# A change to a kernel

A Trainium2 kernel in Tile. Each change is traced through the code before it is run; then its result is given, and at the end why.

## The inputs

From the reference program:

~~~python
kernel_name = 'mk_decoder_preln_d2_seqx_r8_2ca469'
~~~

The reference program's inputs, by name, type and shape:

~~~text
x: float32 [8, 256, 256]
ctx_2048: float32 [8, 64, 256]
mask_BxSx4224_bf0: bool [8, 256, 528]
L0_attn_wq: float32 [256, 256]
L0_attn_bq: float32 [256]
L0_attn_wk: float32 [256, 256]
L0_attn_bk: float32 [256]
L0_attn_wv: float32 [256, 256]
L0_attn_bv: float32 [256]
L0_attn_wo: float32 [256, 256]
L0_attn_bo: float32 [256]
L0_xattn_wq: float32 [256, 256]
L0_xattn_wk: float32 [256, 256]
L0_xattn_wv: float32 [256, 256]
L0_xattn_wo: float32 [256, 256]
L0_ffn_router_weight: float32 [8, 256]
L0_ffn_w_in: float32 [8, 1024, 256]
L0_ffn_w_out: float32 [8, 256, 512]
L0_ffn_bias: float32 [256]
L1_attn_Wq: float32 [16, 256, 16]
L1_attn_bq: float32 [16, 16]
L1_attn_Wk: float32 [4, 256, 16]
L1_attn_bk: float32 [4, 16]
L1_attn_Wv: float32 [4, 256, 16]
L1_attn_bv: float32 [4, 16]
L1_xattn_Wq: float32 [256, 256]
L1_xattn_bq: float32 [256]
L1_xattn_Wkv: float32 [256, 512]
L1_xattn_bkv: float32 [512]
L1_xattn_Wp: float32 [256, 256]
L1_xattn_bp: float32 [256]
L1_ffn_w_router: float32 [256, 16]
L1_ffn_we1: float32 [16, 256, 128]
L1_ffn_we3: float32 [16, 256, 128]
L1_ffn_we2: float32 [16, 128, 256]
L1_ffn_ws1: float32 [256, 512]
L1_ffn_ws3: float32 [256, 512]
L1_ffn_ws2: float32 [512, 256]
~~~

## The kernel

This version passes the check below. Parts that the changes do not touch are left out, as marked.

~~~python
from contextlib import ExitStack
import numpy as np
import concourse.bass as bass
import concourse.tile as tile
from concourse import mybir
from concourse._compat import with_exitstack
from concourse.masks import make_causal_mask, make_identity
F32 = mybir.dt.float32
F32R = mybir.dt.float32r
BF16 = mybir.dt.bfloat16
F16 = mybir.dt.float16
U32 = mybir.dt.uint32
I32 = mybir.dt.int32
U16 = mybir.dt.uint16
U8 = mybir.dt.uint8
AF = mybir.ActivationFunctionType
ALU = mybir.AluOpType
AX = mybir.AxisListType
PSUM = bass.MemoryType.PSUM
DRAM = bass.MemoryType.DRAM
P = 128
B, S, D = 8, 256, 256
M = 64
H, HD = 16, 16
GQ = 4
G = 4
GT = B * S // G
NT = GT // P
BG = B // G
KD = D // P
E0, K0, H0 = 8, 2, 512
E1, K1, H1, HS1 = 16, 4, 128, 512
EPS = 1e-5
MASKED = -1e30
ROUND = 1.5 * 2.0**23
TWO_1024 = float(np.array([1024, 1024], np.float16).view(np.float32)[0])
LN255 = float(np.log(255.0))
LN_UP = float(np.log(16384.0))
PAIRS = ((0, 0), (0, 1), (1, 0))
VP = 3 * HD + 1
@with_exitstack
def decoder(ctx: ExitStack, tc: tile.TileContext, t: dict, out: bass.AP):
    nc = tc.nc
    const = ctx.enter_context(tc.tile_pool(name="const", bufs=1))
    raws = ctx.enter_context(tc.tile_pool(name="weights", bufs=2))
    xp = ctx.enter_context(tc.tile_pool(name="resid", bufs=1))
    shared = ctx.enter_context(tc.tile_pool(name="shared", bufs=2))
    small = ctx.enter_context(tc.tile_pool(name="small", bufs=4))
    dram_rows = ctx.enter_context(tc.tile_pool(name="rows", bufs=1, space=DRAM))
    dram = ctx.enter_context(tc.tile_pool(name="scratch", bufs=2, space=DRAM))
    split_pool = ctx.enter_context(ExitStack())
    ws = [None]
    def open_pool(phase, name, bufs, **where):
        return phase.enter_context(
            tc.tile_pool(name=name, bufs=bufs, reuse_waits="tile", **where)
        )
    def open_split(name, bufs):
        ws[0] = open_pool(split_pool, f"split_{name}", bufs)
# ... lines 59 to 61 left out
    def open_psum(phase, name, same=(), **banks):
        of_tag.clear()
        for tag, bufs in banks.items():
            psum[tag] = open_pool(phase, f"ps_{tag}_{name}", bufs, space=PSUM)
        of_tag.update({tag: "mm" for tag in same})
    def in_psum(tag, shape, name, dtype=F32):
        tag = of_tag.get(tag, tag)
        return psum[tag].tile(shape, dtype, tag=tag, name=name)
    def bank(tag):
        return psum["sc"].tile([P, 512], F32, tag="sc", name=f"sc_{tag}")
    def turned(shape, name, dtype=F32):
        return in_psum("tp", shape, name, dtype)
    def product(shape, name):
        return in_psum("mm", shape, name)
    flip = [0]
    def evacuate(dst, src):
        flip[0] ^= 1
        if flip[0]:
            nc.vector.tensor_copy(dst, src)
        else:
            nc.scalar.copy(dst, src)
# ... lines 83 to 85 left out
    for g in range(G):
        xg = xp.tile([P, NT, D], F32, tag=f"x{g}", name=f"x{g}")
        nc.sync.dma_start(xg, x_tok[g])
        xs.append(xg)
    def load_rows(dst, src):
        n = src.shape[-1]
        view = dst.rearrange("p (k n) -> p k n", n=n)
        nc.sync.dma_start(view, src.rearrange("(k p) n -> p k n", p=P))
        return view
    def load_row(name, src):
        row = const.tile([P, src.shape[-1]], F32, tag=name, name=name)
        nc.sync.dma_start(row, src.partition_broadcast(P))
        return row
    def load_cols(name, src):
        cols = const.tile(list(src.shape), F32, tag=name, name=name)
        nc.sync.dma_start(cols, src)
        return cols
    def high(dst, src, scale=1.0, bias=None):
        if bias is not None:
            nc.scalar.activation(dst, src, AF.Identity, bias=bias, scale=float(scale))
        elif scale != 1.0:
            nc.scalar.mul(dst, src, float(scale))
        else:
            nc.scalar.copy(dst, src)
    def low(dst, src, h, scale=1.0, bias=None):
        h = h.bitcast(F32)
        if bias is not None:
            assert scale == 1.0
            nc.vector.scalar_tensor_tensor(dst, src, bias, h, ALU.add, ALU.subtract)
        elif scale != 1.0:
            nc.vector.scalar_tensor_tensor(dst, src, float(scale), h, ALU.mult, ALU.subtract)
        else:
            nc.vector.tensor_tensor(dst, src, h, ALU.subtract)
    def load_split(name, src, scale=1.0):
        n = src.shape[-1]
        raw = raws.tile([P, KD, n], F32, tag="raw", name=f"raw_{name}", bufs=2)
        nc.sync.dma_start(raw, src.rearrange("(k p) n -> p k n", p=P))
        h = ws[0].tile([P, KD, n], F32R, tag="ws", name=f"{name}_h")
        l = ws[0].tile([P, KD, n], F32R, tag="ws", name=f"{name}_l")
        high(h, raw, scale)
        low(l, raw, h, scale)
        return h, l
# ... lines 128 to 135 left out
    ident = const.tile([P, P], F32, tag="ident", name="ident")
    make_identity(nc, ident)
    causal = raws.tile([P, P], F32, tag="raw", name="causal", bufs=2)
    make_causal_mask(nc, causal, MASKED)
    ident4 = const.tile([P, 4, P], BF16, tag="ident4", name="ident4")
    nc.gpsimd.tensor_copy(ident4, ident.unsqueeze(1).to_broadcast([P, 4, P]))
    ident_bf = ident4[:, 0]
    causal4 = const.tile([P, 4, P], BF16, tag="causal4", name="causal4")
    nc.gpsimd.tensor_copy(causal4, causal.unsqueeze(1).to_broadcast([P, 4, P]))
    causal_bf = causal4[:, 0]
    ones = const.tile([P, P], BF16, tag="ones", name="ones")
    nc.vector.memset(ones, 1.0)
    one_row = const.tile([1, P], F32R, tag="one_row", name="one_row")
    nc.vector.memset(one_row.bitcast(F32), 1.0)
    earlier = const.tile([P, P], BF16, tag="earlier", name="earlier")
    nc.vector.tensor_scalar(earlier, causal, MASKED / 2, None, ALU.is_le)
    blank = const.tile([P, 2, D + 2 * K1], F32, tag="blank", name="blank")
    nc.vector.memset(blank[:, :, D:], 64.0)
    nc.gpsimd.memset(blank[:, :, :D], 0.0)
    minus_half = const.tile([P, NT], F32, tag="minus_half", name="minus_half")
    nc.gpsimd.memset(minus_half, -0.5)
    pos_i = const.tile([P, S], I32, tag="pos_i", name="pos_i")
    nc.gpsimd.iota(pos_i, pattern=[[1, S]], base=0, channel_multiplier=0)
    pos = const.tile([P, S], F32, tag="pos", name="pos")
    nc.vector.tensor_copy(pos, pos_i)
    def load_context(pool, name):
        kv = pool.tile([M, B, D], F32, tag="ctx_kv", name=f"ctx_kv_{name}", bufs=1)
        nc.sync.dma_start(kv, t["ctx"].rearrange("b m d -> m b d"))
        ct = pool.tile([P, KD, B * M], F32, tag="ctx_t", name=f"ctx_t_{name}", bufs=1)
        for k in range(KD):
            tp = turned([P, B, M], f"ctx_t_{name}{k}")
            for b in range(B):
                nc.tensor.transpose(tp[:, b, :], kv[:, b, k * P : (k + 1) * P], ident[:M, :M])
            evacuate(ct[:, k, :], tp.rearrange("p b m -> p (b m)"))
        return kv, ct
    SOON = 200
    def norm_pairs(first, n_tiles, name, rows=None, on_pool=False, bank="tp"):
# ... lines 173 to 175 left out
        stats = small.tile([P, NT, 6], F32, tag="stats", name=f"stats_{name}")
        mv = small.tile([P, NT, 2], F32, tag="mv", name=f"mv_{name}")
# ... lines 178 to 180 left out
        rstd = small.tile([P, NT], F32, tag="rstd", name=f"rstd_{name}")
        some = slice(0, n_tiles)
        with tc.high_priority(offset=SOON):
            nc.gpsimd.tensor_scalar(rstd[:, some], mv[:, some, 1], EPS, None, ALU.add)
            nc.gpsimd.tensor_tensor(rstd[:, some], rstd[:, some], minus_half[:, some], ALU.pow)
            if on_pool:
                shift = small.tile([P, NT], F32, tag="nshift", name=f"nshift_{name}")
                nc.gpsimd.tensor_tensor(shift[:, some], mv[:, some, 0], rstd[:, some], ALU.mult)
                nc.gpsimd.tensor_scalar(shift[:, some], shift[:, some], -1.0, None, ALU.mult)
        for n in range(0, n_tiles, 2):
            if rows is None:
                xn = shared.tile([P, 2, D], F32, tag="xn", name=f"xn_{name}{n}")
# ... lines 193 to 210 left out
    def normalised2(first, n_tiles, name, pool, bufs=2, on_pool=False):
        shape = [P, KD, n_tiles * P]
        xh = pool.tile(shape, F32R, tag="xh", name=f"xh_{name}{first}", bufs=bufs)
        xl = pool.tile(shape, F32R, tag="xl", name=f"xl_{name}{first}", bufs=bufs)
        for n, tp in norm_pairs(first, n_tiles, name, None, on_pool):
            cols = slice(n * P, (n + 2) * P)
            high(xh[:, :, cols], tp)
            low(xl[:, :, cols], tp, xh[:, :, cols])
        return xh, xl
    def products2(ps, terms, row=None):
        for i in range(2 if row else 0):
            nc.tensor.matmul(ps, one_row, row[i], start=(i == 0), stop=False)
        n = 0
        for lhs, rhs in terms:
            for a, b in PAIRS:
                n += 1
                nc.tensor.matmul(
                    ps, lhs[a], rhs[b], start=(n == 1 and not row), stop=(n == 3 * len(terms))
                )
    def project2(ps, lhs, rhs, lcols, rcols, ks=range(KD), row=None):
        products2(
            ps,
            [([a[:, k, lcols] for a in lhs], [b[:, k, rcols] for b in rhs]) for k in ks],
            row,
        )
    def add_row(g, row):
        for n in range(NT):
            nc.gpsimd.tensor_tensor(xs[g][:, n, :], xs[g][:, n, :], row, ALU.add)
    def per_head(ap):
        return ap.unsqueeze(2).to_broadcast([P, H, HD])
    def tile_cols(n):
        return slice(n * P, (n + 1) * P)
    def advance(stream):
        if stream is not None:
            next(stream, None)
    def finish_stream(stream):
        if stream is not None:
            for _ in stream:
                pass
    STACKED = ((0, 0, 0, 1, 1, 2), (0, 1, 2, 0, 1, 0))
    ALIBI_ROW = 6 * HD
    RING = 3
    def stacked(st, parts, heads, b, which):
        rows = parts.rearrange("c (d h) s -> (c d) h s", h=heads)
        at = 0
        while at < 6:
            first = STACKED[which][at]
            n = 1
            while at + n < 6 and STACKED[which][at + n] == first + n:
                n += 1
            nc.sync.dma_start(
                st[at * HD : (at + n) * HD, :heads, :],
                rows[first * HD : (first + n) * HD, :, b * S : (b + 1) * S],
            )
            at += n
    def split_heads(work, name, g, x2, w2, bias, chunks, rows, q):
        scr = dram.tile([3, chunks * rows, GT], BF16, tag=f"scr_{q}", name=f"scr{q}_{name}{g}")
        for c in range(chunks):
            ps = product([P, GT], f"qk{q}_{name}{g}{c}")
            project2(ps[:rows], w2, x2, slice(c * rows, (c + 1) * rows), slice(None))
            three = work.tile([P, 3, GT], BF16, tag="three", name=f"three{q}_{name}{g}{c}", bufs=2)
            f = work.tile([P, GT], F32, tag="qkf", name=f"qkf{q}_{name}{g}{c}", bufs=2)
# ... lines 273 to 278 left out
            nc.gpsimd.tensor_tensor(p[2], f, p[1], ALU.subtract)
            nc.sync.dma_start(
                scr[:, c * rows : (c + 1) * rows, :].rearrange("i r s -> r i s"), three[:rows]
            )
            yield
        return scr
    def split_values(work, name, g, x2, w2, row, heads):
        v = work.tile([P, NT, heads, VP], BF16, tag="v3", name=f"v3_{name}{g}", bufs=3)
        nc.gpsimd.memset(v[:, :, :, VP - 1 :], 1.0)
        n_ch = heads * HD
        per = min(NT, GT // n_ch)
        for n in range(0, NT, per):
# ... lines 291 to 293 left out
            f = work.tile([P, per, heads, HD], F32, tag="vf", name=f"vf_{name}{g}{n}", bufs=2)
# ... lines 295 to 305 left out
    def attention(name, work, ring, top_row, ahead, kv_head, finish, each_slot=None):
        HU = 4
        NU = H // HU
        qk, values, nms, es, ets, os = {}, {}, {}, {}, {}, {}
        def prepare(g):
            x = yield from ahead(g, qk)
            values[g] = x
        def load(s):
            g, b = divmod(s, BG)
            while g not in qk:
                wanted[0] = max(wanted[0], g)
                next(every)
            scr_q, scr_k, k_heads = qk[g]
            stacked(ring[s % RING][0], scr_q, H, b, 0)
            stacked(ring[s % RING][1], scr_k, k_heads, b, 1)
        def maxima(s, c):
            tag = f"{name}{s}{c}"
            qst, kst = ring[s % RING]
            if c == 0:
                nms[s] = work.tile([P, 2, H], F32, tag="nm", name=f"nm_{tag}", bufs=3)
            nm = nms[s]
            def head(ps, h, qi, first):
                nc.tensor.matmul(
                    ps, qst[:top_row, h, qi * P : (qi + 1) * P],
                    kst[:top_row, kv_head(h), : (qi + 1) * P], start=first, stop=False,
                )
# ... lines 332 to 345 left out
        def shift(s):
            tag = f"{name}{s}"
            nm = nms.pop(s)
            parts = work.tile([P, 2, 2, H], BF16, tag="nmp", name=f"nmp_{tag}", bufs=2)
# ... lines 350 to 358 left out
            rows = work.tile([2 * H, 2, P], BF16, tag="nmr", name=f"nmr_{tag}", bufs=2)
            nc.scalar.copy(rows, tp)
            nc.sync.dma_start(
                ring[s % RING][0][top_row : top_row + 2], rows.rearrange("r q t -> r (q t)")
            )
        def weights(s, c):
            tag = f"{name}{s}{c}"
            qst, kst = ring[s % RING]
            e = work.tile([P, 3, 512], F32, tag="e", name=f"e_{tag}", bufs=2)
            def head(ps, h, ki, first):
                nc.tensor.matmul(
                    ps, kst[: top_row + 2, kv_head(h), ki * P : (ki + 1) * P],
                    qst[: top_row + 2, h, ki * P :], start=first, stop=False,
                )
# ... lines 373 to 385 left out
            et = work.tile([P, 2, 3, 512], F16, tag="et", name=f"et_{tag}", bufs=3)
# ... lines 387 to 390 left out
        def outputs(s, c):
# ... lines 392 to 408 left out
            if c == 0:
                os[s] = work.tile([P, 2, H, HD], F32, tag="o", name=f"o_{tag}", bufs=2)
            a = work.tile([P, 2, HU, VP], F32, tag="avs", name=f"avs_{tag}", bufs=2)
            nc.scalar.copy(a, av)
            rz = small.tile([P, 2, HU], F32, tag="rz8", name=f"rz_{tag}")
# ... lines 414 to 421 left out
        def all_prepared():
            for g in range(G):
                while wanted[0] < g:
                    yield
                yield from prepare(g)
# ... lines 427 to 430 left out
        LAG = NU + 2
        AHEAD = 3
        def of(i):
            return units[i] if 0 <= i < len(units) else None
        for i in range(len(units) + LAG + 3):
            wanted[0] = max(wanted[0], (i + AHEAD) // (BG * NU) + 1)
            if u := of(i):
                maxima(*u)
                if u[1] == NU - 1:
                    with tc.high_priority(offset=SOON):
                        shift(u[0])
            if u := of(i - LAG):
                weights(*u)
            advance(every)
            if i % NU == LAG % NU and 2 <= (i + NU - LAG % NU) // NU < B:
                load((i + NU - LAG % NU) // NU)
            if u := of(i - LAG - 1):
                outputs(*u)
            if (u := of(i - LAG - 2)) and u[1] == NU - 1:
                o = os.pop(u[0])
                for qi in range(2):
# ... lines 452 to 454 left out
    def turned_parts(name, o):
        flat = o.rearrange("p h d -> p (h d)")
        tp = turned([P, KD, P], f"tpo_{name}")
        for k in range(KD):
            nc.tensor.transpose(tp[:, k, :], flat[:, tile_cols(k)], ident)
        ot = [
            shared.tile([P, KD, P], F32R, tag=f"ot{i}", name=f"ot{i}_{name}") for i in range(2)
        ]
        high(ot[0], tp)
        low(ot[1], tp, ot[0])
        return ot
    T = B * S
    TS = 2 * P
    PLACE = 2.0**-22
    class Moe:
        def __init__(self, name, experts, k):
            self.name, self.experts, self.k = name, experts, k
            self.steps = (T * k + experts * (TS - 1)) // TS
            self.region = T + TS
            self.width = D + 2 * k
            self.rows = experts * self.region + TS
            self.x = dram_rows.tile([self.rows, self.width], F32, tag=f"x_{name}", name=f"x_{name}")
            self.y = dram_rows.tile([T * k, D], F32, tag=f"y_{name}", name=f"y_{name}")
            self.scattered = []
            self.gathered = []
            self.blank(slice(experts * self.region, self.rows))
        def blank(self, rows):
            return nc.sync.dma_start(
                self.x[rows, :].rearrange("(p i) w -> p i w", p=P), blank[:, :, : self.width]
            )
    def after(instruction, others):
        for o in others:
            tc.add_manual_dep(
                instruction.ins, o.ins.name,
                mybir.DependencyInfo(mybir.DependencyClass.Sync, mybir.DependencyReason.DATA),
                reason="rows in DRAM",
            )
    def scatter(group, members, dst, rows, src, limit):
        r = nc.gpsimd.indirect_dma_start(
            out=dst, out_offset=bass.IndirectOffsetOnAxis(ap=rows, axis=0),
            in_=src, in_offset=None, bounds_check=limit - 1, oob_is_err=False,
        )
        disjoint(group, r)
        members.append(r)
    def disjoint(group, r):
        tc.declare_no_dep(r.ins, group=group, reason="each row has one writer")
        tc.add_to_no_dep_group(group, r.ins)
    moe0, moe1 = Moe("f0", E0, K0), Moe("f1", E1, K1)
    NS = S // P
    class Router:
        def __init__(self, m, pool, weights, each=None, on_pool=False, bank="tp"):
            self.m, self.pool, self.weights = m, pool, weights
            self.each, self.on_pool, self.bank = each, on_pool, bank
            self.top = const.tile([P, T // P, 8], F32, tag="top", name=f"top_{m.name}")
            self.cum = None
            k = m.k
            shape = [P, T // P, k]
            dest = pool.tile(shape, I32, tag="dest_i", name=f"dest_i_{m.name}", bufs=1)
            nc.gpsimd.iota(dest, pattern=[[P * k, T // P], [1, k]], base=0, channel_multiplier=k)
            self.dest = pool.tile(shape, F32, tag="dest", name=f"dest_{m.name}", bufs=1)
            nc.vector.tensor_scalar(self.dest, dest, PLACE, None, ALU.mult)
        def sequence(self, s):
            m, pool = self.m, self.pool
            e, k, tag = m.experts, m.k, f"{m.name}_{s}"
            rows = pool.tile([P, NS, m.width], F32, tag="rows", name=f"rows_{tag}", bufs=4)
            xt = pool.tile([P, KD, S], F32, tag="rxt", name=f"rxt_{tag}", bufs=1)
            for _, tp in norm_pairs(s * NS, NS, f"r{m.name}", rows, self.on_pool, self.bank):
                nc.scalar.copy(xt, tp)
            nc.gpsimd.tensor_copy(rows[:, :, D + k :], self.dest[:, s * NS : (s + 1) * NS])
            yield
            lg = in_psum("rt", [P, NS, e], f"r_{tag}")
            for n in range(NS):
                for c in range(KD):
                    nc.tensor.matmul(
                        lg[:, n, :], xt[:, c, tile_cols(n)], self.weights[:, c, :],
                        start=(c == 0), stop=(c == KD - 1),
                    )
            logits = small.tile([P, NS, e], F32, tag=f"logits{e}", name=f"logits_{tag}")
            nc.vector.tensor_copy(logits, lg)
            yield
            index = small.tile([P, NS, 8], U32, tag="index", name=f"index_{tag}")
            for n in range(NS):
                top = self.top[:, s * NS + n, :]
                nc.vector.max(top, logits[:, n, :])
                nc.vector.max_index(index[:, n, :], top, logits[:, n, :])
            at = rows[:, :, D : D + k]
            nc.vector.tensor_copy(at, index[:, :, :k])
            hot = pool.tile([P, NS, k, e], F32, tag="hot", name=f"hot_{tag}")
            for n in range(NS):
                nc.vector.tensor_tensor(
                    hot[:, n], pos[:, :e].unsqueeze(1).to_broadcast([P, k, e]),
                    at[:, n].unsqueeze(2).to_broadcast([P, k, e]), ALU.is_equal,
                )
            sent = pool.tile([P, NS, e], BF16, tag="sent", name=f"sent_{tag}")
            with nc.allow_low_precision("small whole numbers"):
                nc.vector.tensor_reduce(sent, hot.rearrange("p n k e -> p n e k"), AX.X, ALU.add)
            cum = pool.tile([P, NS + 1, e], BF16, tag="cum", name=f"cum_{tag}")
            if self.cum is None:
                nc.vector.memset(cum[:, 0], 0.0)
            else:
                nc.vector.tensor_copy(cum[:, 0], self.cum[:, NS])
            self.cum = cum
            for n in range(NS):
                nc.vector.tensor_tensor(cum[:, n + 1], cum[:, n], sent[:, n], ALU.add)
            yield
            before = in_psum("rt", [P, NS, e], f"before_{tag}")
            flat = before.rearrange("p n e -> p (n e)")
            nc.tensor.matmul(
                flat, earlier, sent.rearrange("p n e -> p (n e)"), start=True, stop=False
            )
            nc.tensor.matmul(
                flat, ones, cum[:, :NS].rearrange("p n e -> p (n e)"), start=False, stop=True
            )
            place = pool.tile([P, NS, e], F32, tag="place", name=f"place_{tag}")
            nc.vector.scalar_tensor_tensor(
                place, pos[:, :e].unsqueeze(1).to_broadcast([P, NS, e]), float(m.region), before,
                ALU.mult, ALU.add,
            )
            nc.vector.tensor_tensor(
                hot, hot, place.unsqueeze(2).to_broadcast([P, NS, k, e]), ALU.mult
            )
            slot = pool.tile([P, NS, k], F32, tag="slot", name=f"slot_{tag}")
            nc.vector.tensor_reduce(slot, hot, AX.X, ALU.add)
            slot_i = pool.tile([P, NS, k], I32, tag="slot_i", name=f"slot_i_{tag}")
            nc.vector.tensor_copy(slot_i, slot)
            for n in range(NS):
                for j in range(k):
                    scatter(
                        f"to_{m.name}", m.scattered, m.x,
                        slot_i[:, n, j : j + 1].bitcast(U32), rows[:, n], m.rows,
                    )
                    yield
            if self.each:
                self.each(s, xt)
        def gates(self, scale):
            k, name = self.m.k, self.m.name
            shape = [P, T // P, k]
            w = const.tile(shape, F32, tag=f"w_{name}", name=f"w_{name}")
            nc.vector.tensor_tensor(
                w, self.top[:, :, :k], self.top[:, :, 0:1].to_broadcast(shape), ALU.subtract
            )
            last = nc.scalar.activation(w, w, AF.Exp)
            warm = const.tile([P, 1], F32, tag="warm", name=f"warm_{name}")
            after(nc.scalar.activation(warm, minus_half[:, :1], AF.Silu), [last])
            z = const.tile([P, T // P, 1], F32, tag=f"z_{name}", name=f"z_{name}")
            nc.vector.tensor_reduce(z.rearrange("p n o -> p (n o)"), w, AX.X, ALU.add)
            nc.vector.reciprocal(z, z)
            if scale != 1.0:
                nc.vector.tensor_scalar(z, z, scale, None, ALU.mult)
            nc.vector.tensor_tensor(w, w, z.to_broadcast(shape), ALU.mult)
            return w
    def steps_of(router):
        m, pool = router.m, router.pool
        e, n = m.experts, m.steps
        total = in_psum("rt", [P, e], f"total_{m.name}")
        nc.tensor.matmul(total, ones, router.cum[:, NS], start=True, stop=True)
        table = const.tile([P, 3, n], I32, tag=f"table_{m.name}", name=f"table_{m.name}")
        ends = pool.tile([P, e], F32, tag="ends", name=f"ends_{m.name}", bufs=1)
        nc.vector.scalar_tensor_tensor(
            ends, pos[:, :e], float(m.region), total, ALU.mult, ALU.add
        )
        nc.vector.tensor_copy(table[:, 2, :e], ends)
        full = pool.tile([P, e], F32, tag="full", name=f"full_{m.name}", bufs=1)
        nc.vector.tensor_scalar(full, total, TS / 2 - 0.5, 1.0 / TS, ALU.add, ALU.mult)
        nc.vector.tensor_scalar(full, full, ROUND, ROUND, ALU.add, ALU.subtract)
        nc.vector.tensor_scalar(full, full, 1.0, None, ALU.max)
        until = [pool.tile([P, e], F32, tag=f"until{i}", name=f"until{i}_{m.name}", bufs=1) for i in range(2)]
        nc.vector.tensor_copy(until[0], full)
        by = 1
        while by < e:
            nc.vector.tensor_copy(until[1][:, :by], until[0][:, :by])
            nc.vector.tensor_tensor(
                until[1][:, by:], until[0][:, by:], until[0][:, : e - by], ALU.add
            )
            until.reverse()
            by *= 2
        past = pool.tile([P, n, e], F32, tag="past", name=f"past_{m.name}", bufs=1)
        shape = [P, n, e]
        nc.vector.tensor_tensor(
            past, until[0].unsqueeze(1).to_broadcast(shape),
            pos[:, :n].unsqueeze(2).to_broadcast(shape), ALU.is_le,
        )
        which = const.tile([P, n], F32, tag=f"which_{m.name}", name=f"which_{m.name}")
        nc.vector.tensor_reduce(which, past, AX.X, ALU.add)
        nc.vector.tensor_tensor(past, past, full.unsqueeze(1).to_broadcast(shape), ALU.mult)
        first = pool.tile([P, n], F32, tag="first", name=f"first_{m.name}", bufs=1)
        nc.vector.tensor_reduce(first, past, AX.X, ALU.add)
        nc.vector.tensor_tensor(first, pos[:, :n], first, ALU.subtract)
        nc.vector.tensor_scalar(first, first, float(TS), None, ALU.mult)
        nc.vector.scalar_tensor_tensor(first, which, float(m.region), first, ALU.mult, ALU.add)
        nc.vector.tensor_scalar(first, first, float(e * m.region), None, ALU.min)
        nc.vector.tensor_scalar(which, which, float(e - 1), None, ALU.min)
        nc.vector.tensor_copy(table[:, 0], which)
        nc.vector.tensor_copy(table[:, 1], first)
        return table, which
    def experts(m, pool, table, weights, chunks, deep, each_step=None):
        cols = weights.shape[-1]
        n_in = chunks * P
        table, expert = table
        blanks = []
        def loaded(i, at, most):
            return nc.values_load(
                table[0:1, i, at : at + 1], engines=[mybir.EngineType.SP], min_val=0,
                max_val=most, skip_runtime_bounds_check_because="worked out within these bounds",
            )
        def blank_after(e):
            blanks.append(m.blank(bass.ds(loaded(2, e, m.rows - TS), TS)))
            disjoint(f"to_{m.name}", blanks[-1])
        for e in range(2):
            blank_after(e)
        parts = [slice(c, min(c + 1024, cols)) for c in range(0, cols, 1024)]
        def cut(w2, first, n):
            i = first // 1024
            assert (first + n - 1) // 1024 == i
            return [a[:, first - 1024 * i : first - 1024 * i + n] for a in w2[i]]
        for s in range(m.steps):
            tag = f"{m.name}s{s}"
            if s:
                which = bass.ds(loaded(0, s, m.experts - 1), 1)
                first = bass.ds(loaded(1, s, m.rows - TS), TS)
            else:
                which, first = slice(0, 1), slice(0, TS)
            xr = pool.tile([P, 2, m.width], F32, tag="xr", name=f"xr_{tag}", bufs=3)
            raw = []
            for part in parts:
                n = part.stop - part.start
                r = pool.tile([P, n], F32, tag=f"wraw{len(raw)}", name=f"wraw_{tag}_{len(raw)}", bufs=deep)
                nc.sync.dma_start(r, weights[which].rearrange("o p n -> (o p) n")[:, part])
                raw.append(r)
            after(
                nc.sync.dma_start(xr, m.x[first, :].rearrange("(i p) w -> p i w", p=P)),
                m.scattered + blanks[: s + 1],
            )
            if s + 2 < m.experts:
                blank_after(s + 2)
            to = pool.tile([P, 2], I32, tag="to", name=f"to_{tag}", bufs=6)
            near = pool.tile([P, 2, m.k], F32, tag="near", name=f"near_{tag}")
            nc.vector.scalar_tensor_tensor(
                near, xr[:, :, D : D + m.k], expert[:, s : s + 1], xr[:, :, D + m.k :],
                ALU.not_equal, ALU.add,
            )
            nearest = pool.tile([P, 2], F32, tag="nearest", name=f"nearest_{tag}")
            nc.vector.tensor_reduce(nearest, near, AX.X, ALU.min)
            nc.vector.tensor_scalar(to, nearest, 1.0 / PLACE, None, ALU.mult)
            w2 = []
            for j, r in enumerate(raw):
                w2.append(
                    [
                        pool.tile(list(r.shape), F32R, tag=f"w{i}_{j}", name=f"w{i}_{tag}_{j}", bufs=deep)
                        for i in range(2)
                    ]
                )
                high(w2[j][0], r)
                low(w2[j][1], r, w2[j][0])
            tp = turned([P, KD, 2, P], f"tpx_{tag}")
            for i in range(2):
                for k in range(KD):
                    nc.tensor.transpose(tp[:, k, i, :], xr[:, i, tile_cols(k)], ident)
            x2 = [pool.tile([P, KD, TS], F32R, tag=f"xt{i}", name=f"xt{i}_{tag}", bufs=deep) for i in range(2)]
            flat = tp.rearrange("p k i q -> p k (i q)")
            high(x2[0], flat)
            low(x2[1], flat, x2[0])
            h2 = [pool.tile([P, chunks, TS], F32R, tag=f"ht{i}", name=f"ht{i}_{tag}", bufs=deep) for i in range(2)]
            per = min(2, chunks)
            for c in range(0, chunks, per):
                pair = [psum[a].tile([P, per, TS], F32, tag=a, name=f"{a}_{tag}{c}") for a in ("ha", "hb")]
                for i in range(per):
                    for a in range(2):
                        at = a * n_in + (c + i) * P
                        products2(
                            pair[a][:, i],
                            [
                                (cut(w2, 2 * n_in * k + at, P), [x[:, k, :] for x in x2])
                                for k in range(KD)
                            ],
                        )
                gated2([a[:, c : c + per] for a in h2], pair, pool, f"{tag}{c}")
            y = product([P, 2, D], f"y_{tag}")
            for i in range(2):
                products2(
                    y[:, i],
                    [
                        ([h[:, c, tile_cols(i)] for h in h2], cut(w2, 2 * n_in * KD + c * D, D))
                        for c in range(chunks)
                    ],
                )
            ys = pool.tile([P, 2, D], F32, tag="ys", name=f"ys_{tag}", bufs=2)
            at = nc.scalar.copy(ys, y)
            if each_step:
                each_step(s, at)
            for i in range(2):
                scatter(
                    f"from_{m.name}", m.gathered, m.y, to[:, i : i + 1].bitcast(U32),
                    ys[:, i, :], T * m.k,
                )
    def gated2(dst, pair, pool, name):
        shape = list(pair[0].shape)
        sil = pool.tile(shape, F32, tag="sil", name=f"sil_{name}")
        nc.scalar.activation(sil, pair[0], AF.Silu)
        nc.vector.tensor_tensor(sil, sil, pair[1], ALU.mult)
        high(dst[0], sil)
        low(dst[1], sil, dst[0])
    def combine(m, pool, gates, bufs, last=None):
        for s in range(B):
            y = pool.tile([P, NS, m.k, D], F32, tag="rows", name=f"yc_{m.name}{s}", bufs=bufs)
            r = nc.sync.dma_start(
                y.rearrange("p n k d -> p n (k d)"),
                m.y[s * S * m.k : (s + 1) * S * m.k].rearrange("(n p k) d -> p n (k d)", p=P, k=m.k),
            )
            after(r, m.gathered)
            for i in range(NS):
                g, n = divmod(s * NS + i, NT)
                for j in range(m.k):
                    nc.vector.scalar_tensor_tensor(
                        xs[g][:, n, :], y[:, i, j, :], gates[:, s * NS + i, j : j + 1], xs[g][:, n, :],
                        ALU.mult, ALU.add,
                    )
                if last:
                    last(g, n)
    def load_router(name, src, e):
        r = const.tile([P, KD, e], F32, tag=name, name=name)
        nc.sync.dma_start(r, src.rearrange("(k p) e -> p k e", p=P))
        return r
    r0 = load_router("r0", t["l0_router"], E0)
    r1 = load_router("r1", t["l1_router"], E1)
    shared_rows = dram_rows.tile([B, P, KD * S], F32, tag="shared_x", name="shared_x")
    def shared_x(s, xt):
        nc.sync.dma_start(shared_rows[s], xt.rearrange("p k t -> p (k t)"))
    l0_bq4 = const.tile([P, KD], F32, tag="l0_bq4", name="l0_bq4")
    nc.vector.tensor_scalar(l0_bq4, l0_bq, 0.25, None, ALU.mult)
    def attention_ring(pool, k_heads, top_row):
        ring = []
        for i in range(RING):
            st = []
            for name, heads in (("qst", H), ("kst", k_heads)):
                st.append(pool.tile([P, heads, S], BF16, tag=f"{name}{i}", name=f"{name}{i}", bufs=1))
            nc.gpsimd.dma_start(st[1][top_row : top_row + 2], t["ones"][:, :k_heads])
            ring.append(st)
        return ring
    with ExitStack() as phase:
        pool = open_pool(phase, "a0", 2)
        open_psum(phase, "a0", sc=4, tp=2, mm=2)
        ring = attention_ring(pool, H, ALIBI_ROW + 6)
        for st in ring:
            for i in range(2):
                nc.gpsimd.dma_start(st[i][ALIBI_ROW : ALIBI_ROW + 6], t["alibi"][i])
        def ahead0(g, qk):
            x2 = normalised2(g * NT, NT, "a0", pool, 1)
            add_row(g, l0_bo)
            yield
            scr_q = yield from split_heads(pool, "a0", g, x2, l0_wq, l0_bq4, KD, P, 1)
            scr_k = yield from split_heads(pool, "a0", g, x2, l0_wk, l0_bk, KD, P, 0)
            qk[g] = scr_q, scr_k, H
            return (yield from split_values(pool, "a0", g, x2, l0_wv, l0_bv, H))
        def finish0(s, qi, o):
            g, n = divmod(2 * s + qi, NT)
            ps = product([P, D], f"wo0_{s}{qi}")
            project2(ps, turned_parts(f"a0{s}{qi}", o), l0_wo, slice(None), slice(None))
            nc.vector.tensor_tensor(xs[g][:, n, :], ps, xs[g][:, n, :], ALU.add)
        attention("a0", pool, ring, ALIBI_ROW + 6, ahead0, lambda h: h, finish0)
    x_wq, x_wk, x_wv, x_wo = (
        load_split(f"l0x_{n}", t[f"l0x_{n}"], 1.0 / 16 if n == "wq" else 1.0)
        for n in ("wq", "wk", "wv", "wo")
    )
    ctx_parts = [dram_rows.tile([D, B * M], F32, tag=f"ctx{i}", name=f"ctx_part{i}") for i in range(2)]
    with ExitStack() as phase:
        keep = open_pool(phase, "x0_keep", 1)
        open_psum(phase, "x0", sc=3, tp=2, mm=2, rt=1)
        SK = S + M
        ctx_th, ctx_tl = (
            keep.tile([P, KD, B * M], F32R, tag=f"ctx_t{i}", name=f"ctx_t{i}") for i in "hl"
        )
        ctx_kvs = [keep.tile([M, B, D], F32R, tag=f"ctx_kv{i}", name=f"ctx_kv{i}") for i in range(2)]
        with ExitStack() as first:
            pool = open_pool(first, "x0_first", 1)
            ctx_kv, ctx_t = load_context(pool, "x0")
            high(ctx_th, ctx_t)
            low(ctx_tl, ctx_t, ctx_th)
            for dst, src in zip(ctx_parts, (ctx_th, ctx_tl)):
                nc.sync.dma_start(dst.rearrange("(k p) t -> p k t", p=P), src.bitcast(F32))
            high(ctx_kvs[0], ctx_kv)
            low(ctx_kvs[1], ctx_kv, ctx_kvs[0])
        pool = open_pool(phase, "x0", 2)
        router0 = Router(moe0, open_pool(phase, "routes0", 2, side="right"), r0)
        def two_parts(shape, tag, name):
            return [pool.tile(shape, F32R, tag=f"{tag}{i}", name=f"{name}_{i}") for i in range(2)]
        def split2(dst, src, at):
            high(at(dst[0]), src)
            low(at(dst[1]), src, at(dst[0]))
        def ahead_x0(g):
            x2 = normalised2(g * NT, NT, "x0", pool, 2)
            yield
            qt = two_parts([P, KD, GT], "qt", f"qtx{g}")
            kt = two_parts([P, KD, BG, SK], "kt", f"ktx{g}")
            for c in range(KD):
                ps = product([P, GT], f"qx_{g}{c}")
                project2(ps, x_wq, x2, tile_cols(c), slice(None))
                split2(qt, ps, lambda a: a[:, c, :])
                yield
                ps = product([P, BG, S], f"kx_{g}{c}")
                project2(ps, x_wk, x2, tile_cols(c), slice(None))
                split2(kt, ps, lambda a: a[:, c, :, :S])
                for i, src in enumerate((ctx_th, ctx_tl)):
                    nc.gpsimd.tensor_copy(
                        kt[i][:, c, :, S:],
                        src[:, c, g * BG * M : (g + 1) * BG * M]
                        .bitcast(F32).rearrange("p (b m) -> p b m", m=M),
                    )
                yield
            v = two_parts([P, NT, D], "vx", f"vx{g}")
            for n in range(NT):
                ps = product([P, D], f"vx_{g}{n}")
                project2(ps, x2, x_wv, tile_cols(n), slice(None))
                split2(v, ps, lambda a: a[:, n, :])
                yield
            return qt, kt, v
        ready, live = {}, {}
        def first(s):
            g, b = divmod(s, BG)
            tag = f"x0{g}{b}"
            qt, kt, _ = ready[g]
            nm = small.tile([P, 2], F32, tag="nm", name=f"nm_{tag}")
            e = pool.tile([P, 2, SK], F32, tag="ex", name=f"e_{tag}")
            z = small.tile([P, 2], F32, tag="z", name=f"z_{tag}")
            for qi in range(2):
                sc = bank(f"{tag}{qi}")[:, :SK]
                q0 = b * S + qi * P
                project2(
                    sc, qt, [k[:, :, b, :] for k in kt], slice(q0, q0 + P), slice(None)
                )
                nc.vector.tensor_reduce(
                    nm[:, qi : qi + 1], sc, AX.X, ALU.max, negate=True
                )
# ... lines 888 to 891 left out
            rz = small.tile([P, 2], F32, tag="rz2", name=f"rz_{tag}")
# ... lines 893 to 933 left out
        def all_prepared():
            for g in range(G):
                ready[g] = yield from ahead_x0(g)
        STEPS = 9
# ... lines 938 to 959 left out
    with ExitStack() as phase:
# ... lines 961 to 963 left out
        def each_step(s, at):
            if s < T // P:
                g, n = divmod(s, NT)
                after(nc.gpsimd.tensor_tensor(xs[g][:, n], xs[g][:, n], bias0, ALU.add), [at])
        experts(moe0, pool, table0, t["l0_w"], H0 // P, 2, each_step)
        combine(moe0, pool, gates0, 4)
    open_split("1", 14)
# ... lines 971 to 977 left out
    NM = B * M // P
    HALF = H // 2
    TH = 4
# ... lines 981 to 986 left out
    def load_row2(name, src, scale=1.0):
        raw = keep.tile([1, D], F32, tag=f"{name}_raw", name=f"{name}_raw")
        nc.sync.dma_start(raw, src.unsqueeze(0))
        two = [keep.tile([1, D], F32R, tag=f"{name}{i}", name=f"{name}{i}") for i in range(2)]
        high(two[0], raw, scale)
        low(two[1], raw, two[0], scale)
        return two
# ... lines 994 to 997 left out
    vy = keep.tile([P, NM, H, 2, HD], BF16, tag="vy", name="vy")
    off = keep.tile([P, P], F32R, tag="off", name="off")
    vsum = keep.tile([P, H * 2 * HD], F32R, tag="vsum", name="vsum")
    y_wp = [ws[0].tile([P, KD, D], F32R, tag="ws", name=f"y_wp{i}") for i in range(2)]
    scr_k = dram_rows.tile([2 * D, B * M], F32, tag="scr_k", name="scr_k")
    scr_q = {}
    def scale_and_inverse(amax, shape, name):
        s = small.tile(shape, F32, tag="qs", name=f"qs_{name}")
        nc.vector.tensor_scalar(s, amax, 1.0 / 127.0, 1e-8, ALU.mult, ALU.max)
        rs = small.tile(shape, F32, tag="qrs", name=f"qrs_{name}")
        nc.vector.reciprocal(rs, s)
        return s, rs
    def quantised_rows(scr, cols, name, ps_of, sign=1.0):
        y = asks.tile([P, D], F32, tag="y", name=f"y_{name}")
        nc.scalar.copy(y, ps_of())
        yh = y.rearrange("p (h d) -> p h d", d=HD)
        amax = small.tile([P, H], F32, tag="amax", name=f"amax_{name}")
# ... lines 1015 to 1024 left out
        two = asks.tile([P, 2, KD, P], F32R, tag="xtwo", name=f"two_{name}")
        high(two[:, 0], tp, sign)
        low(two[:, 1], tp, two[:, 0], sign)
        nc.sync.dma_start(
            scr[:, cols].rearrange("(m p) t -> p m t", p=P),
            two.rearrange("p c k t -> p (c k) t").bitcast(F32),
        )
        yield
    def load_stack(dst, scr, parts):
        for c, part in enumerate(parts):
            nc.sync.dma_start(
                dst[c * HD : (c + 1) * HD].bitcast(F32),
                scr[part * D : (part + 1) * D].rearrange("(h d) t -> d h t", d=HD),
            )
    def contexts(pool):
        ctx2 = [pool.tile([P, KD, B * M], F32R, tag=f"ctx{i}", name=f"x1ctx{i}") for i in range(2)]
        for i in range(2):
            nc.sync.dma_start(ctx2[i].bitcast(F32), ctx_parts[i].rearrange("(k p) t -> p k t", p=P))
        for n in range(NM):
            def keys(n=n):
                ps = product([P, D], f"ky{n}")
                project2(ps, ctx2, y_wk, tile_cols(n), slice(None), row=y_bk)
                return ps
            yield from quantised_rows(scr_k, tile_cols(n), f"k{n}", keys, -1.0)
        wp_raw = raws.tile([P, KD, D], F32, tag="raw", name="raw_wp", bufs=2)
        nc.sync.dma_start(wp_raw, t["l1x_wp"].rearrange("(k p) n -> p k n", p=P))
        for c in range(KD):
            ps = product([P, B * M], f"vy{c}")
            project2(ps, y_wv, ctx2, tile_cols(c), slice(None))
            yv = pool.tile([P, B * M], F32, tag="yv", name=f"yv{c}")
            nc.scalar.activation(yv, ps, AF.Identity, bias=y_bv[:, c : c + 1])
            amax = small.tile([P, 1], F32, tag="amaxv", name=f"amaxv{c}")
# ... lines 1057 to 1062 left out
            upper = pool.tile([P, B * M], F32, tag="upper", name=f"upper{c}")
            nc.vector.tensor_scalar(upper, yv, 1.0 / 16, ROUND, ALU.mult, ALU.add)
            parts = pool.tile([P, 2, B * M], BF16, tag="vparts", name=f"vparts{c}")
# ... lines 1066 to 1090 left out
    def queries():
        for s in range(B):
# ... lines 1093 to 1099 left out
            for i in range(NS):
                tn = s * NS + i
                def ps_of(i=i, tn=tn):
                    ps = product([P, D], f"q_{tn}")
                    project2(ps, x2, y_wq, tile_cols(i), slice(None), row=y_bq)
                    return ps
                scr_q[tn] = dram.tile([2 * D, P], F32, tag="scr_xq", name=f"scr_xq{tn}", bufs=16)
# ... lines 1107 to 1112 left out
        ring = attention_ring(pool, GQ, ALIBI_ROW)
        def ahead1(g, qk):
            x2 = normalised2(g * NT, NT, "a1", pool, 1)
            yield
            scr_q = yield from split_heads(pool, "a1", g, x2, l1_wq, l1_bq, KD, P, 1)
            scr_k = yield from split_heads(pool, "a1", g, x2, l1_wk, l1_bk, 1, GQ * HD, 0)
            qk[g] = scr_q, scr_k, GQ
            return (yield from split_values(pool, "a1", g, x2, l1_wv, l1_bv, GQ))
        first = open_pool(phase, "x1_first", 1)
        preparing = contexts(first)
        def each_slot():
            advance(preparing)
            if asked[0] < 2 * NS:
                advance(asking)
        def finish1(s, qi, o):
            g, n = divmod(2 * s + qi, NT)
            nc.gpsimd.tensor_tensor(
                xs[g][:, n, :], xs[g][:, n, :], o.rearrange("p h d -> p (h d)"), ALU.add
            )
            if qi:
                attended[0] = s + 1
# ... lines 1134 to 1137 left out
    with ExitStack() as phase:
        pool = open_pool(phase, "x1", 2)
        open_psum(phase, "x1", same=("tp",), sc=4, mm=2, av=1, rt=1)
        kst = pool.tile([P, H, B * M], F32R, tag="xkst", name="xkst", bufs=1)
# ... lines 1142 to 1146 left out
        for i in range(2):
            tl = pool.tile([P, H, P], F32R, tag=f"xqst{i}", name=f"xqst{i}", bufs=1)
# ... lines 1149 to 1152 left out
        for i in range(4):
            tl = pool.tile([P, TH, B * M], F16, tag=f"e16{i}", name=f"e16{i}", bufs=1)
# ... lines 1155 to 1158 left out
        def load_queries(tn):
            while asked[0] <= tn:
                next(asking)
            load_stack(qsts[tn % 2], scr_q.pop(tn), (0, 0, 1))
        n_heads = G * NT * H
        LAG = 14
        e_of, t_of, z_of, av_of, later = {}, {}, {}, {}, []
        def weights_of(hi):
            tn, h = divmod(hi, H)
# ... lines 1168 to 1171 left out
            sc = psum["sc"].tile([P, B * M], F32, tag="sc", name=f"sc_x1{hi}")
# ... lines 1173 to 1175 left out
            if j == 0:
                e_of[chunk] = steps16[chunk % 4]
                if h == 0:
                    z_of[tn] = small.tile([P, H], F32, tag="zx", name=f"z_x1{tn}")
            nm = small.tile([P, 1], F32, tag="nmx", name=f"nm_x1{hi}", bufs=8)
            unused = pool.tile([P, B * M], BF16, tag="unused", name=f"unused_x1{hi}", bufs=3)
# ... lines 1182 to 1186 left out
            if j == TH - 1:
                t_of[chunk] = pool.tile([P, TH * NM, P], F16, tag="eT", name=f"eT{chunk}", bufs=4)
                nc.sync.dma_start_transpose(
                    t_of[chunk], e_of[chunk].rearrange("p h n -> p (h n)")
                )
        def product_of(hi):
            tn, h = divmod(hi, H)
            chunk, j = divmod(hi, TH)
            if h == 0:
                av_of[tn] = psum["av"].tile([P, H, 2, HD], F32, tag="av", name=f"av_x1{tn}")
# ... lines 1197 to 1204 left out
            if h == H - 1:
                later.extend([lambda: finish1(tn), None, None, lambda: finish2(tn), None, None, lambda: finish3(tn)])
        done = {}
        def finish1(tn):
            rz = small.tile([P, H], F32, tag="rz", name=f"rz_x1{tn}")
            nc.vector.reciprocal(rz, z_of.pop(tn))
            a = pool.tile([P, H, 2, HD], F32, tag="avx", name=f"a_x1{tn}")
            nc.scalar.copy(a, av_of.pop(tn))
            o = pool.tile([P, H, HD], F32, tag="o", name=f"o_x1{tn}")
            nc.gpsimd.tensor_tensor(o, a[:, :, 0], a[:, :, 1], ALU.add)
            nc.gpsimd.tensor_tensor(o, o, per_head(rz), ALU.mult)
            done[tn] = o
        def finish2(tn):
            done[tn] = turned_parts(f"x1{tn}", done[tn])
        def finish3(tn):
            g, n = divmod(tn, NT)
            ps = product([P, D], f"wp_x1{tn}")
            project2(ps, done.pop(tn), y_wp, slice(None), slice(None))
            nc.vector.tensor_tensor(xs[g][:, n, :], ps, xs[g][:, n, :], ALU.add)
            s, last = divmod(tn, NS)
            if last:
                routes.append(router1.sequence(s))
        routes = []
        for hi in range(n_heads + LAG + 8):
# ... lines 1229 to 1232 left out
            if 0 <= hi - LAG < n_heads:
                product_of(hi - LAG)
            if later:
                step = later.pop(0)
                if step:
                    step()
# ... lines 1239 to 1246 left out
    with ExitStack() as phase:
# ... lines 1248 to 1250 left out
        for name, src in (("ws1", t["l1_ws1"]), ("ws3", t["l1_ws3"]), ("ws2", t["l1_ws2"])):
            n = src.shape[-1]
            k = src.shape[0] // P
            raw = pool.tile([P, k, n], F32, tag="wsraw", name=f"raw_{name}", bufs=1)
            nc.sync.dma_start(raw, src.rearrange("(k p) n -> p k n", p=P))
            two = [
                pool.tile([P, k, n], F32R, tag=f"{name}{i}", name=f"{name}{i}", bufs=1)
# ... lines 1258 to 1263 left out
        def shared_expert(s):
            x2 = [pool.tile([P, KD, S], F32R, tag=f"sx{i}", name=f"sx{i}_{s}") for i in range(2)]
            xt = pool.tile([P, KD, S], F32, tag="sxt", name=f"sxt_{s}")
            nc.sync.dma_start(xt.rearrange("p k t -> p (k t)"), shared_rows[s])
            high(x2[0], xt)
            low(x2[1], xt, x2[0])
            h2 = [
                pool.tile([P, HS1 // P, S], F32R, tag=f"sh{i}", name=f"sh{i}_{s}", bufs=2)
# ... lines 1272 to 1274 left out
            for c in range(0, HS1 // P, per):
                pair = [
                    psum[a].tile([P, per, S], F32, tag=a, name=f"{a}_s1{s}{c}") for a in ("ha", "hb")
# ... lines 1278 to 1291 left out
        def each_step(s, at):
            if s % 8 == 7 and s // 8 < 5:
                shared_expert(2 + s // 8)
        experts(moe1, pool, table1, t["l1_w"], H1 // P, 3, each_step)
        shared_expert(7)
        combine(
            moe1, pool, gates1, 3,
            last=lambda g, n: nc.sync.dma_start(out_tok[g][:, n], xs[g][:, n]),
        )
def _by_dim(w):
    return w.reshape(w.shape[0], -1, HD).transpose(0, 2, 1).reshape(w.shape[0], -1)
def _cols(v):
    return v.reshape(-1, P).T
def _packed(*weights):
    return np.concatenate(
        [
            w.reshape(w.shape[0], -1, P, w.shape[2]).transpose(0, 2, 1, 3).reshape(w.shape[0], P, -1)
            for w in weights
        ],
        2,
    )
def _alibi():
    start = 2.0 ** (-8.0 / H)
    left = np.array([start * start**h for h in range(H)], np.float32)
    ones, place = np.ones((H, S), np.float32), np.tile(np.arange(S, dtype=np.float32), (H, 1))
    slope = []
    for _ in range(3):
        whole, exponent = np.frexp(left)
        slope.append(np.ldexp(np.round(whole * 2.0**8), exponent - 8).astype(np.float32))
        left = left - slope[-1]
    slope = [s[:, None] * ones for s in slope]
    return np.stack([np.stack([*slope, *[place] * 3]), np.stack([*[place] * 3, *[-s for s in slope]])])
def _laid_out(i):
    def heads(w):
        return w.transpose(1, 0, 2).reshape(D, -1)
# ... lines 1327 to 1369 left out
def kernel(**inputs):
# ... lines 1371 to 1374 left out
    for name, a in _laid_out({k: np.asarray(v) for k, v in inputs.items()}).items():
        arrays[f"in_{name}"] = np.ascontiguousarray(a)
        args[name] = nc.dram_tensor(
            f"in_{name}", a.shape, mybir.dt.from_np(a.dtype), kind="ExternalInput"
        ).ap()
    out = nc.dram_tensor("out", (B, S, D), F32, kind="ExternalOutput").ap()
# ... lines 1381 to 1385 left out
~~~

## The check

Each version is built for the chip and then run in the instruction-level simulator with its race detector on. The run must end, and the outputs must be finite and agree with the reference within bounds. A version can fail by a data race, a semaphore race, a deadlock, NaN or inf, wrong values, a read of memory that it has not written, or a refusal by the build. The simulator fills memory that was never written with NaN and refuses most reads of bytes that still belong to an earlier tile. Tile gives a tile its slot at its first write; tiles of one tag take their slots in the order in which the code first writes them, while other ready work may be reordered; a deadlock over slots is found when the kernel is built.

## Change 1, to the kernel above

~~~diff
--- before.py
+++ after.py
@@ -681,10 +681,10 @@
                 r = pool.tile([P, n], F32, tag=f"wraw{len(raw)}", name=f"wraw_{tag}_{len(raw)}", bufs=deep)
                 nc.sync.dma_start(r, weights[which].rearrange("o p n -> (o p) n")[:, part])
                 raw.append(r)
-            after(
-                nc.sync.dma_start(xr, m.x[first, :].rearrange("(i p) w -> p i w", p=P)),
-                m.scattered + blanks[: s + 1],
-            )
+            r = nc.sync.dma_start(xr, m.x[first, :].rearrange("(i p) w -> p i w", p=P))
+            after(r, m.scattered + blanks[: s + 1])
+            for late in blanks[s + 1 :]:
+                tc.declare_no_dep(r.ins, late.ins, reason="rows of later experts")
             if s + 2 < m.experts:
                 blank_after(s + 2)
             to = pool.tile([P, 2], I32, tag="to", name=f"to_{tag}", bufs=6)
~~~

### Trace

1. The diff, in order.
 - The `xr` load in `experts` is first bound to `r`. It has the same queue (SP), source `m.x[first, :]` and destination `xr`.
 - `after(r, m.scattered + blanks[: s + 1])` has the same manual waits as before.
 - A new loop over `blanks[s + 1 :]` calls `tc.declare_no_dep(r.ins, late.ins, ...)`. It touches only edges between the load from DRAM tile `m.x` and blanks already traced. No tag, shape, pool, bank or byte count changes.

2. Name `r`. Each weight tile is stored by `raw.append(r)` before the rebinding, and `for j, r in enumerate(raw)` binds it afresh. `high(w2[j][0], r)` therefore still gets a weight tile. `late` has no other use in `experts`. Closed.

3. Which blanks lose an edge? Before the loop, `for e in range(2): blank_after(e)` leaves two.
 - s=0: the length is 2, so waits cover [0] and `late` is blank 1; then blank 2 is issued.
 - s=3: the length is 5, so waits cover 0..3 and `late` is blank 4.
 - moe0, s=6: the length is 8 and `late` is blank 7.
 - s=7..22: the slice is empty and all eight are waited for.
 - moe1: `late` exists through s=14; steps 15..46 have none.

 Exactly one blank, that of expert s+1, may now be in flight beside load s.

4. Can step s belong to expert s+1 or later? `full` is forced to at least 1 by `ALU.max`, so the cumulative ends satisfy until[j] >= j+1. `which` counts the ends with until <= s, and only j <= s-1 can qualify, so which <= s. Blank `which` is always inside `blanks[: s + 1]`. At s=0 the code uses expert 0, rows 0..255, and waits for blank 0.

5. Do the bytes of load s meet blank s+1?
 - For moe0, T=2048, TS=256, region=2304. A load of expert e starts at e*2304 + i*256 with i < full.
 - `full` rounds (total+127.5)/256: total 1 gives 0.502, hence 1; 256 gives 1.498, hence 1; 257 gives 1.502, hence 2; 2048 gives 8.498, hence 8. The last load thus ends by e*2304+2048.
 - Blank s+1 starts at (s+1)*2304+total, at least 2304 above the base of expert s.
 - At s=0 this is rows 0..255 against 2304 or later. At s=6, expert at most 6, the load ends by 15872 and blank 7 starts at 16128 or later.

 The ranges are disjoint.

6. Steps past the last used one? `first` is capped at e*region = 18432, reading 18432..18687. Blank 7 ends by 7*2304+2048+256 = 18432, so it stops at that boundary. moe1 has 16*2304 = 36864 and its blank 15 ends there at most. These steps cannot arise before all `full` sums are passed, which is at least step 8 or 16, where `late` is empty anyway.

7. Could the dropped edge have carried another wait transitively?
 - The scatters are all in `m.scattered` and stay as Sync edges.
 - The constructor's blank of the spare rows is outside the no-dep group. The blanks traced later are writes to the same DRAM tile and are ordered after it, and blank 0 remains an explicit predecessor of every load.
 - Blanks 0..s are named one by one, so an earlier blank is not reached only through s+1.
 - Load s+1 names blank s+1 in its own `after`, so its contents are awaited when they are first needed.

 The Trainium skill's DMA page says DMAs on the same queue are not ordered and a reader needs the writer's completion. Every true writer keeps such a wait.

8. The opposite direction: is a later blank writing what a load reads? `blank_after(s + 2)` is traced after load s and is not exempted against it. The new declaration pairs only load s with blank s+1, traced earlier. Even unordered, its rows are those of a higher expert by step 5.

9. Tail padding and NaN. A load reads at most 255 rows past `total`; blank e writes 256 rows from `ends`, which covers them. When total is 0, one load reads exactly the blanked rows. These writes are all awaited.

10. The call itself. Passing code uses `tc.declare_no_dep(r.ins, group=..., reason=...)` after issuing the instruction, so a late declaration is accepted. The positional second instruction is a form the printed lines do not demonstrate. An edge removed between two existing instructions cannot create a cycle, and no slot order changes. Whether the detector judges dynamic rows by real addresses is not printed either; the scatters and blanks of one group already run unordered on disjoint dynamic rows.

11. Weighing. No omitted helper decides this. The riskiest access is load s beside the blank of expert s+1. It is closed by `nc.vector.tensor_scalar(full, full, 1.0, None, ALU.max)`, which keeps the expert of step s at or below s, together with the region spacing. What remains is the unseen form of the call. The version is expected to pass.

Verdict before the run: it passes the check (chance of passing: 86 in 100).

### Result

The version passed the check.

## Why change 1 passed

A near version failed with a data race:

~~~text
RaceCondition: Single-core race (core 0)
READ(x_f0_146) without proper synchronization with prior op WRITE(x_f0_146) that updates DMASW1_49 to 48, but this READ only waited on DMASW1_49 >= 32. Both are SDMA packets (numbered per (queue, engine) ring, over the whole run, in the order their producers registered them): prior is packet #17 on SWDGE queue 0 (qPoolDynamic) engine 1; current is packets on HWDGE queue of SP (qSPDynamicHW) engines 0,1,2,3,4,5,6,7,8,9,10,11,12,13,14,15 (#114 on engine 0): different DMA queues, and nothing but a waited semaphore orders packets across queues. Remedy: wait the earlier DMA's semaphore before issui [cut]
[cut]
~~~

From that version to this one:

~~~diff
--- before.py
+++ after.py
@@ -683,6 +683,7 @@
                 raw.append(r)
             r = nc.sync.dma_start(xr, m.x[first, :].rearrange("(i p) w -> p i w", p=P))
-            tc.declare_no_dep(r.ins, group=f"to_{m.name}", reason="its rows' writers are named")
             after(r, m.scattered + blanks[: s + 1])
+            for late in blanks[s + 1 :]:
+                tc.declare_no_dep(r.ins, late.ins, reason="rows of later experts")
             if s + 2 < m.experts:
                 blank_after(s + 2)
~~~

The change frees a load of `m.x` from its edge to a write whose rows it never reads. The place to break was the set of writers let go. `for late in blanks[s + 1 :]:` names at most one blank per load, that of expert s+1. Because `full` is at least 1, step s uses expert at most s. Its reads end by base+2048, while the next expert's base is 2304 further on. No scatter is exempted, and `after(r, m.scattered + blanks[: s + 1])` names the scatters and the blanks of experts 0..s.

The near version instead declared the load free of the whole group `to_{m.name}`, which `disjoint` fills with every scatter and every blank from `blank_after`. Its message reports a READ of `x_f0_146` that waited for 32 where a Pool-queue write brings `DMASW1_49` to 48. One DMA's 16 were missing. That write is a scatter: in the printed code only `scatter` writes `m.x` from the Pool queue, and the blanks go out on SP.

`after` stood in that version too, so naming the writers there did not secure the wait. How the group declaration displaced it is not printed; likely it overrides named edges to members.

The rule comes from the message and the DMA page: across queues only a waited semaphore orders packets.

On a chip. No chip run of this version is shown, and a pass in the simulator leaves that open.

The trace in hindsight. Steps 4 and 5 decided it for the blanks, and the trace's numbers recount: 15872 against 16128, 18432 as the cap, 23 and 47 steps. Step 7 is thinner than it reads. It rests the scatters on "stay as Sync edges", but the near version printed the same `after` call and still raced. What differs here is that only pairs with later blanks are exempted, which the step did not weigh. Step 7's ordering of the constructor's blank and step 10's view of the call rest on unseen builder behaviour. The pass settles that the pairwise form builds, and that the simulator reports no race for these inputs; other routings are not run.

To carry over. When a dependency is declared away, list every member the declaration covers: a group name may take in true writers that a manual edge, as here, does not bring back, while a pair names only the one shown disjoint, though a declaration onto a write can also drop waits of other accesses.
